# Layer-1 wide path: the one-hot row mask is held in the spare half of the segment-sum PSUM banks, and the Vector engine's step order is rearranged to suit

A Trainium2 kernel in raw Bass, reviewed for correctness before it was run.

## The reference

~~~python
import numpy as np
import jax
import jax.numpy as jnp
def _softmax(x, axis=-1):
    return jax.nn.softmax(x, axis=axis)
def _gelu(x):
    return jax.nn.gelu(x, approximate=True)
def _silu(x):
    return jax.nn.silu(x)
def _sigmoid(x):
    return jax.nn.sigmoid(x)
def _layernorm(x, axis=-1, eps=1e-05):
    m = jnp.mean(x, axis=axis, keepdims=True)
    v = jnp.var(x, axis=axis, keepdims=True)
    return (x - m) / jnp.sqrt(v + eps)
def _scatter_add(tgt, idx, src, axis=0):
    return tgt.at[idx].add(src)
def _segment_sum(src, seg, n):
    return jax.ops.segment_sum(src, seg, n)
kernel_name = 'mk_gnn_preln_d2_gnn_r8_c7384d'
def setup_inputs(seed: int=0):
    np.random.seed(seed)
    _w = jnp.asarray
    def _rec_inputs():
        import jax
        import jax.numpy as jnp
        _gk = jax.random.key(seed)
        x = -0.0009044 + 1 * jax.random.normal(jax.random.fold_in(_gk, 1), (12500, 16), jnp.float32)
        _s = jax.random.randint(jax.random.fold_in(_gk, 2), (200000,), 0, 12500, jnp.int32)
        _d = jax.random.randint(jax.random.fold_in(_gk, 3), (200000,), 0, 12500, jnp.int32)
        _loop = jnp.arange(12500, dtype=jnp.int32)
        src = jnp.concatenate([_s, _d, _loop])
        dst = jnp.concatenate([_d, _s, _loop])
        _o = jnp.argsort(dst, stable=True)
        src = src[_o]
        dst = dst[_o]
        edge_attr_16 = 0.000254407 + 0.99978 * jax.random.normal(jax.random.fold_in(_gk, 11), (412500, 16), jnp.float32)
        edge_attr_8 = -5.3897e-05 + 0.999841 * jax.random.normal(jax.random.fold_in(_gk, 12), (412500, 8), jnp.float32)
        node_vec1 = -0.00472126 + 0.997171 * jax.random.normal(jax.random.fold_in(_gk, 14), (12500, 1), jnp.float32)
        return (x, src, dst, edge_attr_16, edge_attr_8, node_vec1)
    x, src, dst, edge_attr_16, edge_attr_8, node_vec1 = _rec_inputs()
    def _L0_gnn_setup():
        import jax, jax.numpy as jnp
        import numpy as np
        N_NODES = 12500
        N_EDGES = 62500
        IND = 16
        OUT = 16
        EDGE_DIM = 16
        HID = IND * OUT
        BN_EPS = 1e-05
        key = jax.random.key(seed)
        ks = jax.random.split(key, 12)
        x = jax.random.normal(ks[0], (N_NODES, IND), dtype=jnp.float32)
        edge_index = jax.random.randint(ks[1], (2, N_EDGES), 0, N_NODES, dtype=jnp.int64)
        edge_attr = jax.random.normal(ks[2], (N_EDGES, EDGE_DIM), dtype=jnp.float32)
        W1 = jax.random.normal(ks[3], (EDGE_DIM, HID), dtype=jnp.float32) * (1.0 / np.sqrt(EDGE_DIM))
        b1 = jnp.zeros((HID,), dtype=jnp.float32)
        W2 = jax.random.normal(ks[4], (HID, HID), dtype=jnp.float32) * (1.0 / np.sqrt(HID))
        b2 = jnp.zeros((HID,), dtype=jnp.float32)
        root = jax.random.normal(ks[5], (IND, OUT), dtype=jnp.float32) * (1.0 / np.sqrt(IND))
        bias = jnp.zeros((OUT,), dtype=jnp.float32)
        gamma = jnp.ones((OUT,), dtype=jnp.float32)
        beta = jnp.zeros((OUT,), dtype=jnp.float32)
        return {'x': x, 'edge_index': edge_index, 'edge_attr': edge_attr, 'W1': W1, 'b1': b1, 'W2': W2, 'b2': b2, 'root': root, 'bias': bias, 'gamma': gamma, 'beta': beta}
    _L0_gnn_all = _L0_gnn_setup()
    _L0_gnn_in = {k: v for k, v in _L0_gnn_all.items() if k in ('W1', 'b1', 'W2', 'b2', 'root', 'bias', 'gamma', 'beta')}
    del _L0_gnn_all
    def _L1_gnn_setup():
        import jax, jax.numpy as jnp
        import numpy as np
        N_NODES = 12500
        N_EDGES = 400000
        D_NODE = 16
        D_EDGE = 8
        D_HIDDEN = 16
        key = jax.random.key(seed)
        ks = jax.random.split(key, 8)
        node_features = jax.random.normal(ks[0], (N_NODES, D_NODE), dtype=jnp.float32)
        edge_attr_e3nn = jax.random.normal(ks[1], (N_EDGES, D_EDGE), dtype=jnp.float32)
        node_attr_scalar_raw = jax.random.normal(ks[2], (N_NODES, 1), dtype=jnp.float32)
        W_msg_tp = jax.random.normal(ks[3], (D_NODE, D_EDGE, D_HIDDEN), dtype=jnp.float32)
        W_msg_lin = jax.random.normal(ks[4], (D_HIDDEN, D_HIDDEN), dtype=jnp.float32)
        W_upd_tp = jax.random.normal(ks[5], (D_NODE, D_HIDDEN, D_HIDDEN), dtype=jnp.float32)
        W_upd_lin = jax.random.normal(ks[6], (D_HIDDEN, D_NODE), dtype=jnp.float32)
        edge_index = jax.random.randint(ks[7], (2, N_EDGES), 0, N_NODES, dtype=jnp.int64)
        return {'node_features': node_features, 'edge_attr_e3nn': edge_attr_e3nn, 'node_attr_scalar_raw': node_attr_scalar_raw, 'W_msg_tp': W_msg_tp, 'W_msg_lin': W_msg_lin, 'W_upd_tp': W_upd_tp, 'W_upd_lin': W_upd_lin, 'edge_index': edge_index}
    _L1_gnn_all = _L1_gnn_setup()
    _L1_gnn_in = {k: v for k, v in _L1_gnn_all.items() if k in ('W_msg_tp', 'W_msg_lin', 'W_upd_tp', 'W_upd_lin')}
    del _L1_gnn_all
    return {'x': x, 'src': src, 'dst': dst, 'edge_attr_16': edge_attr_16, 'edge_attr_8': edge_attr_8, 'node_vec1': node_vec1, 'L0_gnn_W1': _L0_gnn_in['W1'], 'L0_gnn_b1': _L0_gnn_in['b1'], 'L0_gnn_W2': _L0_gnn_in['W2'], 'L0_gnn_b2': _L0_gnn_in['b2'], 'L0_gnn_root': _L0_gnn_in['root'], 'L0_gnn_bias': _L0_gnn_in['bias'], 'L0_gnn_gamma': _L0_gnn_in['gamma'], 'L0_gnn_beta': _L0_gnn_in['beta'], 'L1_gnn_W_msg_tp': _L1_gnn_in['W_msg_tp'], 'L1_gnn_W_msg_lin': _L1_gnn_in['W_msg_lin'], 'L1_gnn_W_upd_tp': _L1_gnn_in['W_upd_tp'], 'L1_gnn_W_upd_lin': _L1_gnn_in['W_upd_lin']}
def reference(x, src, dst, edge_attr_16, edge_attr_8, node_vec1, L0_gnn_W1, L0_gnn_b1, L0_gnn_W2, L0_gnn_b2, L0_gnn_root, L0_gnn_bias, L0_gnn_gamma, L0_gnn_beta, L1_gnn_W_msg_tp, L1_gnn_W_msg_lin, L1_gnn_W_upd_tp, L1_gnn_W_upd_lin):
    import jax
    import jax.numpy as jnp
    def _L0_gnn_ref(x, edge_index, edge_attr, W1, b1, W2, b2, root, bias, gamma, beta):
        import jax, jax.numpy as jnp
        import numpy as np
        N_NODES = 12500
        N_EDGES = 62500
        IND = 16
        OUT = 16
        EDGE_DIM = 16
        HID = IND * OUT
        BN_EPS = 1e-05
        n_nodes, ind = x.shape
        out_dim = root.shape[1]
        src, dst = (edge_index[0], edge_index[1])
        h = jax.nn.relu(edge_attr @ W1 + b1)
        w_edge = (h @ W2 + b2).reshape(-1, ind, out_dim)
        msgs = jnp.einsum('ei,eio->eo', x[src], w_edge)
        aggr = jax.ops.segment_sum(msgs, dst, num_segments=n_nodes)
        out = aggr + x @ root + bias
        mean = out.mean(axis=0)
        var = out.var(axis=0)
        out = (out - mean) / jnp.sqrt(var + BN_EPS) * gamma + beta
        return jax.nn.relu(out)
    def _L1_gnn_ref(node_features, edge_attr_e3nn, node_attr_scalar_raw, W_msg_tp, W_msg_lin, W_upd_tp, W_upd_lin, edge_index):
        import jax, jax.numpy as jnp
        import numpy as np
        N_NODES = 12500
        N_EDGES = 400000
        D_NODE = 16
        D_EDGE = 8
        D_HIDDEN = 16
        n_nodes = node_features.shape[0]
        row = edge_index[0]
        col = edge_index[1]
        norm_msg_tp = 1.0 / np.float32(np.sqrt(D_NODE * D_EDGE))
        norm_upd_tp = 1.0 / np.float32(np.sqrt(D_NODE * D_HIDDEN))
        norm_lin = 1.0 / np.float32(np.sqrt(D_HIDDEN))
        x_j = node_features[col]
        m = jnp.einsum('ei,ej,ijh->eh', x_j, edge_attr_e3nn, W_msg_tp) * norm_msg_tp
        m = jax.nn.silu(m)
        m = m @ W_msg_lin * norm_lin
        agg = jax.ops.segment_sum(m, row, num_segments=n_nodes)
        u = jnp.einsum('ni,nh,ihk->nk', node_features, agg, W_upd_tp) * norm_upd_tp
        u = jax.nn.silu(u)
        u = u @ W_upd_lin * norm_lin
        return node_features + u
    edge_index = jnp.stack([src, dst])
    h = jnp.maximum(_layernorm(x, axis=-1), 0.0)
    x = x + _L0_gnn_ref(h, edge_index, edge_attr_16, L0_gnn_W1, L0_gnn_b1, L0_gnn_W2, L0_gnn_b2, L0_gnn_root, L0_gnn_bias, L0_gnn_gamma, L0_gnn_beta)
    h = jnp.maximum(_layernorm(x, axis=-1), 0.0)
    x = x + _L1_gnn_ref(h, edge_attr_8, node_vec1, L1_gnn_W_msg_tp, L1_gnn_W_msg_lin, L1_gnn_W_upd_tp, L1_gnn_W_upd_lin, edge_index)
    return x
_drawn_inputs = setup_inputs
def setup_inputs(seed=0):
    import zlib
    import numpy as np
    out = dict(_drawn_inputs(seed))
    spreads = {'L0_gnn_b1': (0.0, 0.1),
     'L0_gnn_b2': (0.0, 0.1),
     'L0_gnn_bias': (0.0, 0.1),
     'L0_gnn_gamma': (1.0, 0.2),
     'L0_gnn_beta': (0.0, 0.1)}
    factors = {}
    for name, (base, spread) in spreads.items():
        noise = np.random.default_rng([zlib.crc32(name.encode()), seed]).standard_normal(out[name].shape)
        drawn = base * np.exp(spread * noise) if base else spread * noise
        out[name] = jnp.asarray(drawn.astype(out[name].dtype))
    for name, factor in factors.items():
        out[name] = (out[name] * factor).astype(out[name].dtype)
    return out
~~~

## The kernel before

This version passed the check below.

Parts that the change does not touch are left out, as marked.

~~~python
import math
from contextlib import ExitStack, contextmanager
import numpy as np
import concourse.bass as bass
from concourse import mybir
P = 128
D = 16
T = 8
GE = P * T
W = 2
WIDE = 4
ACT_TILES = 3
RING = 4
AHEAD = 3
TP = T - WIDE
TABLES = TP + 1
HR = P // D
HI = 2 * HR
LN_EPS = 1e-5
BN_EPS = 1e-5
f32, bf16, f32r = mybir.dt.float32, mybir.dt.bfloat16, mybir.dt.float32r
i32, i16 = mybir.dt.int32, mybir.dt.int16
ALU = mybir.AluOpType
ACT = mybir.ActivationFunctionType
X = mybir.AxisListType.X
# ... lines 26 to 59 left out
def semaphores(nc):
    held = []
    with ExitStack() as c:
        def sem(name):
            held.append(c.enter_context(nc.semaphore(name)))
# ... lines 65 to 67 left out
class Shapes:
    def __init__(self, n, e):
# ... lines 70 to 79 left out
        self.BP = T * self.NC
        self.LC = 2 * math.ceil(math.ceil(n / HI) / 4)
        self.LO = math.ceil(n / HI)
        assert self.LC <= 512 and HI * self.LO <= n + P
def build(nc, x, src, dst, ea16, ea8, W1, b1, W2, b2, root, bias, gamma, beta,
          Wmsg, Wmsg_lin, Wupd, Wupd_lin, out):
    S = Shapes(x.shape[0], src.shape[0])
    with ExitStack() as ctx:
        def sb(name, shape, dt, c=ctx):
            return c.enter_context(nc.sbuf_tensor(name, shape, dt))
# ... lines 90 to 92 left out
        k.rows = nc.dram_tensor("gather_rows", (S.N, 2 * D), f32, kind="Internal").ap()
        k.dst_rows = nc.dram_tensor("dst_rows", (S.G, GE), i16, kind="Internal").ap()
        k.src_rows = nc.dram_tensor("src_rows", (S.G, GE), i16, kind="Internal").ap()
        k.sums = [nc.dram_tensor(f"sums{t}", (S.N + P, D), f32, kind="Internal").ap()
                  for t in range(TABLES)]
        k.q_rows = nc.dram_tensor("q_rows", (P * S.BP, 3 * P), bf16, kind="Internal").ap()
        k.sums_all = nc.dram_tensor("sums_all", (S.N, D), f32, kind="Internal").ap()
# ... lines 100 to 105 left out
        k.weight25 = sb("weight25", [P, 1], f32)
        k.iota = sb("iota", [P, W * P], bf16)
        k.valid = sb("valid", [P, S.BP], f32)
        k.zeros = sb("zeros", [P, 512], f32)
# ... lines 110 to 144 left out
def setup(nc, S, k, sem, src, dst, x, W1, b1, W2, b2, root, bias, gamma, beta):
    G, chunks = S.G, S.chunks
    CH = len(chunks)
    with ExitStack() as c:
        def sb(name, shape, dt):
            return c.enter_context(nc.sbuf_tensor(name, shape, dt))
        def ps(name):
            return c.enter_context(nc.psum_tensor(name, [P, 4, P], f32))
# ... lines 153 to 167 left out
        ps_d = [ps(f"ps_d{i}") for i in range(2)]
        ps_s = [ps(f"ps_s{i}") for i in range(2)]
        tab_in = [[sem(f"tab_in{w}{i}") for i in range(CH)] for w in "ds"]
        rows_out = sem("rows_out")
# ... lines 172 to 209 left out
        def _(pool):
# ... lines 211 to 220 left out
            pool.affine_select(out=k.valid[:, :], in_=k.valid[:, :], compare_op=ALU.is_ge, fill=0.0,
                               base=S.N - 1, pattern=[[-P, S.BP]], channel_multiplier=-1).then_inc(cst, 1)
            pool.iota(iota_i[:, :], pattern=[[1, W * P]], base=0, channel_multiplier=0).then_inc(cst, 1)
            pool.iota(pidx_i[:, :], pattern=[[0, 1]], base=0, channel_multiplier=1).then_inc(cst, 1)
            pool.iota(k.weight[:, :].bitcast(i32), pattern=[[0, 1]], base=(187 << 23),
                      channel_multiplier=-(1 << 23)).then_inc(cst, 1)
            def permute(w, i, done):
# ... lines 228 to 243 left out
        def _(v):
            link = chain(v, dve)
            v.wait_ge(cst, 6)
            v.tensor_copy(k.iota[:, :], iota_i[:, :])
            v.memset(lohi[:, :, :], 0.0)
            link(v.tensor_copy(k.pidx[:, :], pidx_i[:, :]))
# ... lines 250 to 266 left out
            def spread_in(i):
                n = chunks[i][1]
                need(v, spread, i - 1)
                v.tensor_tensor(diag[i % 2][0:n, :, 0:n],
                                k.ident[0:n, 0:n].unsqueeze(1).broadcast_to([n, 4, n]),
                                vals[0:n, i, :].unsqueeze(2).broadcast_to([n, 4, n]), ALU.mult
                                ).then_inc(diag_ready, 1)
            def spread_out(i):
                g0, n = chunks[i]
                v.wait_ge(spread, i + 1)
                y = ps_s[i % 2]
                v.tensor_copy(k.first[:, g0:g0 + n], y[:, 0, 0:n])
                v.tensor_copy(k.first_node[:, g0:g0 + n], y[:, 2, 0:n])
# ... lines 280 to 285 left out
            def body(ch, s, use):
# ... lines 287 to 289 left out
                v.tensor_tensor(k.agg[:, bass.ds(ch * T, T), :], y[:, :, D:2 * D],
                                k.bias[:, :].unsqueeze(1).broadcast_to([P, T, D]), ALU.add
                                ).then_inc(lin.taken, 1)
            each(v, S.NC, body, head=2 + S.NC % 2)
# ... lines 294 to 324 left out
        def _(a):
# ... lines 326 to 343 left out
            for i, (g0, n) in enumerate(chunks):
                a.wait_ge(tr_s, i + 1)
                for h in range(2):
                    last = a.activation(k.src[:, g0:g0 + n, 4 * h:4 * h + 4],
                                        ps_s[h][:, :, 0:n].rearrange("p t g -> p g t"), ACT.Copy)
                last.then_inc(ev_s, 1)
        @block.tensor
        def _(pe):
# ... lines 352 to 355 left out
            for i, (g0, n) in enumerate(chunks):
                pe.wait_ge(s_flt, i + 1)
                need(pe, ev_s, i)
                for t in range(T):
                    last = pe.transpose(ps_s[t // 4][:, t % 4, 0:n], flt[1][i][:, t::T], k.ident[0:n, 0:n])
                last.then_inc(tr_s, 1)
                pe.wait_ge(d_flt, i + 1)
# ... lines 363 to 369 left out
            for i, (g0, n) in enumerate(chunks):
                pe.wait_ge(diag_ready, i + 1)
                need(pe, vals_out, i - 1)
                pe.matmul(ps_s[i % 2][:, :, 0:n], k.ones[0:n, :], diag[i % 2][0:n, :, 0:n],
                          start=True, stop=True).then_inc(spread, 1)
class NodesIn:
    def __init__(self, nc, S, k, sem, c):
        def sb(name, shape, dt):
            return c.enter_context(nc.sbuf_tensor(name, shape, dt))
# ... lines 379 to 428 left out
class Norm:
    def __init__(self, nc, S, sem, c, name):
        def sb(n, shape):
            return c.enter_context(nc.sbuf_tensor(f"{name}_{n}", shape, f32))
# ... lines 433 to 436 left out
    def vector(self, v, link, x, h):
        def over(t):
            return t[:, :].unsqueeze(2).broadcast_to(self.shape)
        link(v.tensor_reduce(self.mean[:, :], x[:, :, :], X, ALU.add))
        link(v.tensor_scalar_mul(self.mean[:, :], self.mean[:, :], 1.0 / D))
# ... lines 442 to 453 left out
class NodeLinear:
    def __init__(self, nc, S, sem, c, name, src, weights, width):
# ... lines 456 to 458 left out
        self.xT = [c.enter_context(nc.sbuf_tensor(f"{name}_xT{i}", [P, P], f32)) for i in range(2)]
        self.ps_t = [c.enter_context(nc.psum_tensor(f"{name}_pt{i}", [P, P], f32)) for i in range(2)]
        self.ring = 2 * self.pieces if self.pieces <= 2 else self.pieces
        self.out = [c.enter_context(nc.psum_tensor(f"{name}_po{i}", [P, self.cols], f32))
# ... lines 463 to 503 left out
def layer0(nc, S, k, sem, c, ea16, n_passes):
    G = S.G
    def sb(name, shape, dt):
        return c.enter_context(nc.sbuf_tensor(name, shape, dt))
    def ps(name, shape, dt=f32):
        return c.enter_context(nc.psum_tensor(name, shape, dt))
# ... lines 510 to 534 left out
    with nc.Fori(0, n_passes) as _:
        with nc.Block() as block:
# ... lines 537 to 562 left out
            def _(a):
# ... lines 564 to 567 left out
                def edges_hi(g, s, use):
                    a.wait_ge(ea_in[s], 16 * (use + 1))
                    need(a, q["e_turned"], g)
                    a.activation(ea_parts[:, :, 0:3, :],
                                 ea[s][:, :, :].unsqueeze(2).broadcast_to([P, T, 3, D]),
                                 ACT.Copy).then_inc(q["e_hi"], 1)
                def edges_mid(g):
                    a.wait_ge(q["e_res"], g + 1)
                    a.activation(ea_parts[:, :, 3:5, :],
                                 ea_res[:, :, :].unsqueeze(2).broadcast_to([P, T, 2, D]),
                                 ACT.Copy).then_inc(q["e_mid"], 1)
                def edges_T(g, s):
# ... lines 580 to 683 left out
            def _(v):
                link = chain(v, q["l0_dve"])
                set_windows(v, link, k, S.B, W)
                link(v.scalar_tensor_tensor(k.rel[:, :, :],
                                            k.win[:, :].unsqueeze(2).broadcast_to([P, G, T]), float(-P),
                                            k.dst[:, :, :], ALU.mult, ALU.add))
                def edges_res(g, s):
# ... lines 691 to 700 left out
                def unit(g, r, u, lap):
# ... lines 702 to 706 left out
                    v.tensor_tensor(prod[u % 2][:, :, :, :], ps_w[u][:, :, :, :],
                                    xg[r][:, 2 * u:2 * u + 2, 0:D].unsqueeze(2).broadcast_to([P, 2, D, D]),
                                    ALU.mult).then_inc(q["multiplied"], 1)
                def sum_unit(g, s, u):
# ... lines 711 to 728 left out
                def one_hot(g, s, tiles):
                    if tiles[0] == 0:
                        need(v, q["scattered"], g - 1)
                    for t in tiles:
                        last = v.tensor_scalar(hot[s][:, t, :], k.iota[:, :],
                                               k.rel[:, bass.ds(g, 1), t:t + 1].rearrange("p g t -> p (g t)"),
                                               None, ALU.is_equal)
# ... lines 736 to 778 left out
def between(nc, S, k, sem, c, Wmsg, Wmsg_lin, Wupd_lin):
    def sb(name, shape, dt=f32):
        return c.enter_context(nc.sbuf_tensor(name, shape, dt))
    bd_jh = sb("bd_jh", [P, T, P])
    bd_msg = sb("bd_msg", [P, T, P])
    J = Wmsg.shape[1]
    t0, sums, mean, var = sb("bn_t0", [P, S.BP, D]), sb("bn_s", [P, D]), sb("bn_m", [P, D]), sb("bn_v", [P, D])
    res = [sb(f"q_res{i}", [P, 4, P]) for i in range(2)]
    ps_m = c.enter_context(nc.psum_tensor("ps_m", [P, 2, D], f32))
# ... lines 788 to 816 left out
    def _(v):
        link = chain(v, n["bt_dve"])
        valid = k.valid[:, :].unsqueeze(2).broadcast_to([P, S.BP, D])
        def over(t):
            return t[:, :].unsqueeze(1).broadcast_to([P, S.BP, D])
        agg = k.agg[:, :, :]
        link(v.tensor_tensor(t0[:, :, :], agg, valid, ALU.mult))
# ... lines 824 to 847 left out
                y = lin.bank(s, j)[:, :].rearrange("p (b w) -> p b w", w=P)
                v.tensor_tensor(res[j][:, :, :], y, k.Q[:, bass.ds(b0, 4), 0, :],
                                ALU.subtract).then_inc(lin.taken, 1)
            for j in range(2):
                piece, b0 = c_ * 2 + j, c_ * T + 4 * j
                v.wait_ge(n["q_mid"], piece + 1)
                v.tensor_tensor(k.Q[:, bass.ds(b0, 4), 2, :], res[j][:, :, :],
                                k.Q[:, bass.ds(b0, 4), 1, :], ALU.subtract).then_inc(n["q_lo"], 1)
        each(v, S.NC, body, head=2 + S.NC % 2)
    @block.scalar
    def _(a):
        a.wait_ge(n["bd_in"], 16 * T)
        a.activation(bd_msg[:, :, :].rearrange("p b (h j) -> p b h j", j=J),
                     bd_jh[:, :, :].rearrange("p b (j h) -> p b h j", j=J),
                     ACT.Copy).then_inc(n["bd_turned"], 1)
        a.wait_ge(n["bn_var"], 1)
        a.activation(mean[:, :], var[:, :], ACT.Sqrt).then_inc(n["bn_sd"], 1)
        norm.scalar(a)
        def parts(c_, s, use):
            if not isinstance(c_, int) or c_ + 1 < S.NC:
                lin.copy(a, c_ + 1, 1 - s)
            for j in range(2):
                piece, b0 = c_ * 2 + j, c_ * T + 4 * j
                a.wait_ge(lin.done, piece + 1)
                y = lin.bank(s, j)[:, :].rearrange("p (b w) -> p b w", w=P)
                a.activation(k.Q[:, bass.ds(b0, 4), 0, :], y, ACT.Copy).then_inc(n["q_hi"], 1)
            for j in range(2):
                piece, b0 = c_ * 2 + j, c_ * T + 4 * j
                a.wait_ge(lin.taken, piece + 1)
                a.activation(k.Q[:, bass.ds(b0, 4), 1, :], res[j][:, :, :], ACT.Copy).then_inc(n["q_mid"], 1)
        lin.copy(a, 0, 0)
        each(a, S.NC, parts, head=3 - S.NC % 2, tail=1)
    @block.tensor
    def _(pe):
        for r in range(2):
            pe.wait_ge(n["bn_part"], r + 1)
            pe.matmul(ps_m[:, r, :], k.ones[:, :], sums[:, :], start=True, stop=True).then_inc(n["bn_sum"], 1)
        pe.wait_ge(n["bd_turned"], 1)
        pe.wait_ge(n["h1_ready"], 1)
        lin.tensor(pe, k.ident[:, :])
def layer1(nc, S, k, sem, c, ea8, n_passes):
    G, J = S.G, ea8.shape[1]
    NORM = float(1.0 / np.float32(np.sqrt(D * J)))
    def sb(name, shape, dt):
        return c.enter_context(nc.sbuf_tensor(name, shape, dt))
    def ps(name, shape, dt=f32):
        return c.enter_context(nc.psum_tensor(name, shape, dt))
    ea = [sb(f"e8_{s}", [P, T, J], f32) for s in range(2)]
    dst_row = [sb(f"dst_row{s}", [P, GE], i16) for s in range(2)]
    src_row = [sb(f"src_row{s}", [P, TP, P], i16) for s in range(2)]
    hotT = [sb(f"hotT{s}", [P, GE], bf16) for s in range(2)]
    same = [sb(f"same{s}", [P, TP, P], bf16) for s in range(2)]
    q_win = [sb(f"q_win{s}", [P, 3 * P], bf16) for s in range(2)]
    node_id = sb("node_id", [P, G], f32)
    prod = [sb(f"prod1_{s}", [P, 4, D, J], f32) for s in range(2)]
    pre = [sb(f"pre{s}", [P, T, D], f32) for s in range(2)]
    msg = [sb(f"msg1_{s}", [P, T, D], f32) for s in range(2)]
    msg_res = sb("msg1_res", [P, TP, D], f32)
    NP = 3 * D + 1
    parts = [sb(f"parts1_{s}", [P, TP, 3 * (D + 1)], bf16) for s in range(2)]
    halves = [sb(f"halves{s}", [P, WIDE, D, 2], f32r) for s in range(2)]
    def part_of(s, a):
        return parts[s][:, :, :].rearrange("p t (f a) -> p t f a", a=3)[:, :, 0:D, a]
    total = [sb(f"total{s}", [P, TP, D], f32) for s in range(2)]
    gap = sb("gap", [P, G, TP], f32)
    row_f = [sb(f"row_f{s}", [P, TP], f32) for s in range(2)]
    row = [sb(f"row{s}", [P, TP], i32) for s in range(2)]
    ps_q = [ps(f"ps_q1{u}", [P, 4, D, J]) for u in range(2)]
    ps_s = [ps(f"ps_s1{s}", [P, T, 64]) for s in range(2)]
    iota_col = sb("iota_col", [P, 2 * S.LC], i16)
    src_i = sb("src_int", [P, G, WIDE], i32)
    src_col = sb("src_col", [P, G, WIDE], f32)
    minus_col = sb("minus_col", [P, G, WIDE], f32)
    square = sb("square", [P, ACT_TILES, 2 * S.LC], bf16)
    src_r = sb("src_r", [P, G, WIDE], f32)
    mask_r = sb("mask_r", [P, WIDE, HI], f32)
    hot_col = [sb(f"hot_col{s}", [P, WIDE, 2, S.LC], f32r) for s in range(2)]
    placed = [sb(f"placed{s}", [P, WIDE, HI, D, 2], f32r) for s in range(2)]
    acc = sb("acc_wide", [P, 4, S.LC], f32)
    ps_wide = ps("ps_wide", [P, 4, 512])
    names = ("l1_dve l1_tables hotT_ready same_ready gathered mult1 red1 silu_ready n_hi n_res n_mid n_lo "
             "summed total_ready rowf_ready row_ready scatters_begun "
             "half_hi half_lo mask_ready col_ready squared col_ready_act place_ready wide_done acc_added").split()
    q = {n: sem(n) for n in names}
    in_sems = {n: [sem(f"{n}{s}") for s in range(2)] for n in ("e8_in", "drow_in", "srow_in", "win_in")}
    added = [sem(f"sum_added{t}") for t in range(TP)]
    weights_set, tables_dve, iota_set = sem("weights_set"), sem("tables_dve"), sem("iota_set")
    with ExitStack() as c_:
        first_windows(nc, k, sem, c_, "l1", k.first_node)
    with nc.Block() as block:
        @block.gpsimd
        def _(pool):
            pool.iota(iota_col[:, :], pattern=[[1, 2 * S.LC]], base=0, channel_multiplier=0).then_inc(iota_set, 1)
            pool.wait_ge(iota_set, 1)
        @block.vector
        def _(v):
            link = chain(v, tables_dve)
            v.memset(acc[:, :, :], 0.0)
            v.tensor_scalar(gap[:, :, :], k.src[:, :, 0:TP], k.trash[:, 0:1], None, ALU.subtract)
            link(v.tensor_copy(src_i[:, :, :], k.src[:, :, TP:]))
            link(v.tensor_scalar(src_i[:, :, :], src_i[:, :, :], int(math.log2(HI)), None,
                                 ALU.arith_shift_right))
            link(v.tensor_copy(src_col[:, :, :], src_i[:, :, :]))
            v.tensor_scalar_mul(minus_col[:, :, :], src_col[:, :, :], -1.0)
            link(v.scalar_tensor_tensor(src_r[:, :, :], src_col[:, :, :], float(-HI), k.src[:, :, TP:],
                                        ALU.mult, ALU.add))
            for s in range(2):
                v.tensor_copy(parts[s][:, :, 3 * D:NP], k.weight[:, :].unsqueeze(1).broadcast_to([P, TP, 1])
                              ).then_inc(weights_set, 1)
            v.wait_ge(weights_set, 2)
    with nc.Fori(0, n_passes) as _:
        with nc.Block() as block:
            @block.sync
            def _(sp):
                sp.wait_ge(q["l1_tables"], 1)
                def load(g, s, use):
                    e0 = min(g * GE, S.E - GE) if isinstance(g, int) else g * GE
                    need(sp, q["mult1"], (g - 1) * 2)
                    need(sp, q["hotT_ready"], g - 1)
                    need(sp, q["same_ready"], g - 1)
                    need(sp, q["gathered"], (g - 1) * 2)
                    at = sp.value_load(k.win_i[0:1, bass.ds(g, 1)], min_val=0, max_val=P * (S.BP - 1))
                    sp.dma_start(q_win[s][:, :], k.q_rows[bass.ds(at, P), :]
                                 ).then_inc(in_sems["win_in"][s], 16)
                    sp.dma_start(ea[s][:, :, :].rearrange("p t f -> p (t f)"),
                                 ea8[bass.ds(e0, GE), :].rearrange("(p t) f -> p (t f)", t=T)
                                 ).then_inc(in_sems["e8_in"][s], 16)
                    sp.dma_start(dst_row[s][:, :],
                                 k.dst_rows[bass.ds(g, 1), :].broadcast_to([P, GE])
                                 ).then_inc(in_sems["drow_in"][s], 16)
                    sp.dma_start(src_row[s][:, 0:TP, :].rearrange("p t f -> p (t f)"),
                                 k.src_rows[bass.ds(g, 1), 0:TP * P].broadcast_to([P, TP * P])
                                 ).then_inc(in_sems["srow_in"][s], 16)
                each(sp, G, load, tail=2)
            @block.vector
            def _(v):
                link = chain(v, q["l1_dve"])
                set_windows(v, link, k, P * (S.BP - 1), P)
                link(v.tensor_scalar(node_id[:, :], k.win[:, :], k.pidx[:, 0:1], None, ALU.add))
                v.sem_inc(q["l1_tables"], 1)
                def one_hot(g, s, use):
                    v.wait_ge(in_sems["drow_in"][s], 16 * (use + 1))
                    need(v, q["gathered"], (g - 1) * 2)
                    v.tensor_scalar(hotT[s][:, :], dst_row[s][:, :], node_id[:, bass.ds(g, 1)], None,
                                    ALU.is_equal).then_inc(q["hotT_ready"], 1)
                def same_source(g, s, use):
                    v.wait_ge(in_sems["srow_in"][s], 16 * (use + 1))
                    need(v, q["summed"], g - 1)
                    for t in range(TP):
                        last = v.tensor_scalar(same[s][:, t, :], src_row[s][:, t, :],
                                               k.src[:, bass.ds(g, 1), t:t + 1].rearrange("p g t -> p (g t)"),
                                               None, ALU.is_equal)
                    last.then_inc(q["same_ready"], 1)
                def unit(g, s, u, use):
                    n = g * 2 + u
                    if u == 0:
                        v.wait_ge(in_sems["e8_in"][s], 16 * (use + 1))
                    v.wait_ge(q["gathered"], n + 1)
                    need(v, q["red1"], n - 1)
                    v.tensor_tensor(prod[u][:, :, :, :], ps_q[u][:, :, :, :],
                                    ea[s][:, 4 * u:4 * u + 4, :].unsqueeze(2).broadcast_to([P, 4, D, J]),
                                    ALU.mult).then_inc(q["mult1"], 1)
                def sum_unit(g, s, u):
                    n = g * 2 + u
                    v.wait_ge(q["mult1"], n + 1)
                    if u == 0:
                        need(v, q["silu_ready"], g - 1)
                    v.tensor_reduce(pre[s][:, 4 * u:4 * u + 4, :],
                                    prod[u][:, :, :, :], X,
                                    ALU.add).then_inc(q["red1"], 1)
                def residue(g, s):
                    v.wait_ge(q["n_hi"], g + 1)
                    need(v, q["n_lo"], g)
                    v.tensor_tensor(msg_res[:, :, :], msg[s][:, 0:TP, :], part_of(s, 0),
                                    ALU.subtract).then_inc(q["n_res"], 1)
                def half_low(g, s):
                    v.wait_ge(q["half_hi"], g + 1)
                    need(v, q["place_ready"], g - 1)
                    v.tensor_tensor(halves[s][:, :, :, 1], msg[s][:, TP:, :],
                                    halves[s][:, :, :, 0].bitcast(f32), ALU.subtract).then_inc(q["half_lo"], 1)
                def low(g, s):
                    v.wait_ge(q["n_mid"], g + 1)
                    v.tensor_tensor(part_of(s, 2), msg_res[:, :, :], part_of(s, 1),
                                    ALU.subtract).then_inc(q["n_lo"], 1)
                def columns(g, s):
                    need(v, q["wide_done"], g - 1)
                    for w in range(WIDE - ACT_TILES):
                        last = v.tensor_scalar(
                            hot_col[s][:, w, :, :].rearrange("p a b -> p (a b)"),
                            iota_col[:, :], src_col[:, bass.ds(g, 1), w], None, ALU.is_equal)
                    last.then_inc(q["col_ready"], 1)
                def place(g, s):
                    need(v, q["wide_done"], g - 1)
                    v.wait_ge(q["half_lo"], g + 1)
                    v.tensor_tensor(mask_r[:, :, :], k.iota[:, 0:HI].unsqueeze(1).broadcast_to([P, WIDE, HI]),
                                    src_r[:, bass.ds(g, 1), :].rearrange("p g w -> p (g w)")
                                    .unsqueeze(2).broadcast_to([P, WIDE, HI]), ALU.is_equal
                                    ).then_inc(q["mask_ready"], 1)
                    v.wait_ge(q["mask_ready"], g + 1)
                    v.tensor_tensor(
                        placed[s][:, :, :, :, :].rearrange("p w r f a -> p w r (f a)"),
                        mask_r[:, :, :].unsqueeze(3).broadcast_to([P, WIDE, HI, 2 * D]),
                        halves[s][:, :, :, :].bitcast(f32).rearrange("p w f a -> p w (f a)").unsqueeze(2)
                        .broadcast_to([P, WIDE, HI, 2 * D]), ALU.mult).then_inc(q["place_ready"], 1)
                def rows_to(g, s):
                    v.wait_ge(q["summed"], g + 1)
                    need(v, q["row_ready"], g - 1)
                    v.scalar_tensor_tensor(row_f[s][:, 0:TP], ps_s[s][:, 0:TP, D], k.weight25[:, 0:1],
                                           gap[:, bass.ds(g, 1), 0:TP].rearrange("p g t -> p (g t)"),
                                           ALU.is_lt, ALU.mult).then_inc(q["rowf_ready"], 1)
                one_hot(0, 0, 0)
                same_source(0, 0, 0)
                def body(g, s, use):
                    ahead = not isinstance(g, int)
                    unit(g, s, 0, use)
                    if ahead or g >= 1:
                        residue(g - 1, 1 - s)
                    sum_unit(g, s, 0)
                    if ahead or g + 1 < G:
                        one_hot(g + 1, 1 - s, use if s == 0 else use + 1)
                    unit(g, s, 1, use)
                    if ahead or g >= 1:
                        low(g - 1, 1 - s)
                        half_low(g - 1, 1 - s)
                    sum_unit(g, s, 1)
                    if ahead or g >= 2:
                        rows_to(g - 2, s)
                    if ahead or g >= 1:
                        place(g - 1, 1 - s)
                    if ahead or g >= 1:
                        columns(g - 1, 1 - s)
                    if ahead or g + 1 < G:
                        same_source(g + 1, 1 - s, use if s == 0 else use + 1)
                each(v, G, body, head=4, tail=2)
                residue(G - 1, 1)
                low(G - 1, 1)
                half_low(G - 1, 1)
                place(G - 1, 1)
                columns(G - 1, 1)
                rows_to(G - 2, 0)
                rows_to(G - 1, 1)
                v.wait_ge(q["wide_done"], G)
                v.tensor_tensor(acc[:, :, :], acc[:, :, :], ps_wide[:, :, 0:S.LC],
                                ALU.add).then_inc(q["acc_added"], 1)
                v.wait_ge(q["acc_added"], 1)
            @block.scalar
            def _(a):
                def silu(g, s):
                    a.wait_ge(q["red1"], g * 2 + 2)
                    need(a, q["n_res"], g - 1)
                    need(a, q["half_lo"], g - 1)
                    a.activation(msg[s][:, :, :], pre[s][:, :, :], ACT.Silu,
                                 scale=NORM).then_inc(q["silu_ready"], 1)
                def hi(g, s):
                    a.wait_ge(q["silu_ready"], g + 1)
                    need(a, q["summed"], g - 1)
                    a.activation(part_of(s, 0), msg[s][:, 0:TP, :], ACT.Copy).then_inc(q["n_hi"], 1)
                def half_high(g, s):
                    a.wait_ge(q["silu_ready"], g + 1)
                    need(a, q["place_ready"], g - 1)
                    a.activation(halves[s][:, :, :, 0], msg[s][:, TP:, :], ACT.Copy).then_inc(q["half_hi"], 1)
                def mid(g, s):
                    a.wait_ge(q["n_res"], g + 1)
                    a.activation(part_of(s, 1), msg_res[:, :, :], ACT.Copy).then_inc(q["n_mid"], 1)
                def total_out(g, s):
                    a.wait_ge(q["rowf_ready"], g + 1)
                    for t in range(TP):
                        need(a, added[t], 16 * (g - 1))
                    a.activation(total[s][:, 0:TP, :], ps_s[s][:, 0:TP, 0:D], ACT.Copy
                                 ).then_inc(q["total_ready"], 1)
                def rows_out(g, s):
                    a.activation(row[s][:, 0:TP], row_f[s][:, 0:TP], ACT.Identity, bias=k.trash[:, 0:1]
                                 ).then_inc(q["row_ready"], 1)
                def squares(g):
                    need(a, q["wide_done"], g - 1)
                    need(a, q["col_ready_act"], g)
                    for n in range(ACT_TILES):
                        last = a.activation(square[:, n, :], iota_col[:, :], ACT.Square,
                                            bias=minus_col[:, bass.ds(g, 1), WIDE - ACT_TILES + n])
                    last.then_inc(q["squared"], 1)
                def columns(g, s):
                    a.wait_ge(q["squared"], g + 1)
                    a.activation(hot_col[s][:, WIDE - ACT_TILES:, :, :].rearrange("p w a b -> p (w a b)"),
                                 square[:, :, :].rearrange("p w b -> p (w b)"), ACT.Relu,
                                 bias=k.ones[:, 0:1], scale=-1.0).then_inc(q["col_ready_act"], 1)
                def body(g, s, use):
                    silu(g, s)
                    hi(g, s)
                    half_high(g, s)
                    squares(g)
                    mid(g, s)
                    if not isinstance(g, int) or g >= 2:
                        total_out(g - 2, s)
                        rows_out(g - 2, s)
                    columns(g, s)
                each(a, G, body, head=4)
                total_out(G - 2, 0)
                rows_out(G - 2, 0)
                total_out(G - 1, 1)
                rows_out(G - 1, 1)
            @block.tensor
            def _(pe):
                pe.wait_ge(q["l1_tables"], 1)
                def gather(g, s, use):
                    pe.wait_ge(q["hotT_ready"], g + 1)
                    pe.wait_ge(in_sems["win_in"][s], 16 * (use + 1))
                    for u in range(2):
                        need(pe, q["mult1"], g * 2 + u - 1)
                        for w in range(4):
                            t = 4 * u + w
                            for part in range(3):
                                last = pe.matmul(ps_q[u][:, w, :, :].rearrange("p h j -> p (h j)"),
                                                 hotT[s][:, t * P:(t + 1) * P],
                                                 q_win[s][:, part * P:(part + 1) * P],
                                                 start=(part == 0), stop=(part == 2))
                        last.then_inc(q["gathered"], 1)
                def sum_rows(g, s):
                    pe.wait_ge(q["n_lo"], g + 1)
                    pe.wait_ge(q["same_ready"], g + 1)
                    need(pe, q["total_ready"], g - 1)
                    for t in range(TP):
                        for part in range(3):
                            n = D + 1 if part == 0 else D
                            last = pe.matmul(ps_s[s][:, t, 0:n], same[s][:, t, :],
                                             parts[s][:, t, :].rearrange("p (f a) -> p f a", a=3)[:, 0:n, part],
                                             start=(part == 0), stop=(part == 2), skip_group_check=True)
                    last.then_inc(q["summed"], 1)
                def sum_wide(g, s):
                    pe.wait_ge(q["place_ready"], g + 1)
                    pe.wait_ge(q["col_ready"], g + 1)
                    pe.wait_ge(q["col_ready_act"], g + 1)
                    for w in range(WIDE):
                        for part in range(2):
                            for r in range(2):
                                for a in range(2):
                                    last = pe.matmul(
# ... lines 1184 to 1186 left out
                                        start=isinstance(g, int) and g == 0 and w == 0 and part == 0,
                                        stop=isinstance(g, int) and g == G - 1 and w == WIDE - 1 and part == 1,
                                        skip_group_check=True)
                    last.then_inc(q["wide_done"], 1)
# ... lines 1191 to 1201 left out
            def _(pool):
                def scatter(g, s, use):
                    pool.wait_ge(q["row_ready"], g + 1)
                    pool.wait_ge(q["total_ready"], g + 1)
                    for t in range(TP):
                        need(pool, added[t], 16 * g)
# ... lines 1208 to 1216 left out
    with ExitStack() as c_:
        chunks = [(i, min(P, S.LO - i * P)) for i in range(math.ceil(S.LO / P))]
        turned = c_.enter_context(nc.sbuf_tensor("turned", [P, len(chunks), 2, P], f32))
# ... lines 1220 to 1236 left out
        def _(sp):
            table = k.sums[TP][0:HI * S.LO, :].rearrange("(c r) f -> c (r f)", r=HI)
            full, (i, n) = len(chunks) - 1, chunks[-1]
            sp.wait_ge(t_copied, len(pieces))
# ... lines 1241 to 1245 left out
def finish(nc, S, k, sem, c, Wupd, out):
    FP = 125
    FC = S.N * D // FP
    NLIN = float(1.0 / np.float32(np.sqrt(D)))
    NUPD = float(1.0 / np.float32(np.sqrt(D * D)))
    def sb(name, shape, dt=f32, c=c):
        return c.enter_context(nc.sbuf_tensor(name, shape, dt))
# ... lines 1253 to 1310 left out
    with ExitStack() as c_:
# ... lines 1312 to 1322 left out
        def _(v):
            def body(ch, s, use):
                for j in range(4):
# ... lines 1326 to 1329 left out
                    v.tensor_tensor(prod[j % 2][:, :, :, :],
                                    upd.bank(s, j)[:, :].rearrange("p (b h k) -> p b h k", b=2, h=D),
                                    k.agg[:, bass.ds(b0, 2), :].unsqueeze(3).broadcast_to([P, 2, D, D]),
                                    ALU.mult).then_inc(upd.taken, 1)
                    v.wait_ge(upd.taken, n + 1)
# ... lines 1335 to 1367 left out
_INS = ["x", "src", "dst", "edge_attr_16", "edge_attr_8", "L0_gnn_W1", "L0_gnn_b1", "L0_gnn_W2",
        "L0_gnn_b2", "L0_gnn_root", "L0_gnn_bias", "L0_gnn_gamma", "L0_gnn_beta", "L1_gnn_W_msg_tp",
        "L1_gnn_W_msg_lin", "L1_gnn_W_upd_tp", "L1_gnn_W_upd_lin"]
def kernel(**inputs):
# ... lines 1372 to 1377 left out
    for name in _INS:
        a = _np.ascontiguousarray(inputs[name])
        arrays[f"in_{name}"] = a
        args.append(nc.dram_tensor(f"in_{name}", a.shape, _mybir.dt.from_np(a.dtype), kind="ExternalInput").ap())
    out = nc.dram_tensor("out", inputs["x"].shape, _mybir.dt.float32, kind="ExternalOutput").ap()
# ... lines 1383 to 1386 left out
~~~

## The change

The row mask that `place` builds each group moves from its own SBUF tensor into the unused tile slots 4 to 7 of `ps_s[s]`. The large `placed` multiply then has one PSUM input and one SBUF input instead of two SBUF inputs, which keeps it off the read interface shared with GpSimd, and the SBUF tensor is freed. Because the mask now shares a bank with the segment sums, `place` waits for the bank's previous reader. `low`, which releases the next segment sum, moves behind `place`.

~~~diff
--- before.py
+++ after.py
@@ -919,9 +919,8 @@
     src_col = sb("src_col", [P, G, WIDE], f32)
     minus_col = sb("minus_col", [P, G, WIDE], f32)
     square = sb("square", [P, ACT_TILES, 2 * S.LC], bf16)
     src_r = sb("src_r", [P, G, WIDE], f32)
-    mask_r = sb("mask_r", [P, WIDE, HI], f32)
     hot_col = [sb(f"hot_col{s}", [P, WIDE, 2, S.LC], f32r) for s in range(2)]
     placed = [sb(f"placed{s}", [P, WIDE, HI, D, 2], f32r) for s in range(2)]
     acc = sb("acc_wide", [P, 4, S.LC], f32)
     ps_wide = ps("ps_wide", [P, 4, 512])
@@ -1038,16 +1037,18 @@
                     last.then_inc(q["col_ready"], 1)
                 def place(g, s):
                     need(v, q["wide_done"], g - 1)
                     v.wait_ge(q["half_lo"], g + 1)
-                    v.tensor_tensor(mask_r[:, :, :], k.iota[:, 0:HI].unsqueeze(1).broadcast_to([P, WIDE, HI]),
+                    need(v, q["total_ready"], g - 1)
+                    mask_r = ps_s[s][:, TP:TP + WIDE, 0:HI]
+                    v.tensor_tensor(mask_r, k.iota[:, 0:HI].unsqueeze(1).broadcast_to([P, WIDE, HI]),
                                     src_r[:, bass.ds(g, 1), :].rearrange("p g w -> p (g w)")
                                     .unsqueeze(2).broadcast_to([P, WIDE, HI]), ALU.is_equal
                                     ).then_inc(q["mask_ready"], 1)
                     v.wait_ge(q["mask_ready"], g + 1)
                     v.tensor_tensor(
                         placed[s][:, :, :, :, :].rearrange("p w r f a -> p w r (f a)"),
-                        mask_r[:, :, :].unsqueeze(3).broadcast_to([P, WIDE, HI, 2 * D]),
+                        mask_r.unsqueeze(3).broadcast_to([P, WIDE, HI, 2 * D]),
                         halves[s][:, :, :, :].bitcast(f32).rearrange("p w f a -> p w (f a)").unsqueeze(2)
                         .broadcast_to([P, WIDE, HI, 2 * D]), ALU.mult).then_inc(q["place_ready"], 1)
                 def rows_to(g, s):
                     v.wait_ge(q["summed"], g + 1)
@@ -1066,26 +1067,26 @@
                     if ahead or g + 1 < G:
                         one_hot(g + 1, 1 - s, use if s == 0 else use + 1)
                     unit(g, s, 1, use)
                     if ahead or g >= 1:
-                        low(g - 1, 1 - s)
                         half_low(g - 1, 1 - s)
                     sum_unit(g, s, 1)
                     if ahead or g >= 2:
                         rows_to(g - 2, s)
                     if ahead or g >= 1:
                         place(g - 1, 1 - s)
+                        low(g - 1, 1 - s)
                     if ahead or g >= 1:
                         columns(g - 1, 1 - s)
                     if ahead or g + 1 < G:
                         same_source(g + 1, 1 - s, use if s == 0 else use + 1)
                 each(v, G, body, head=4, tail=2)
                 residue(G - 1, 1)
+                half_low(G - 1, 1)
+                rows_to(G - 2, 0)
+                place(G - 1, 1)
                 low(G - 1, 1)
-                half_low(G - 1, 1)
-                place(G - 1, 1)
                 columns(G - 1, 1)
-                rows_to(G - 2, 0)
                 rows_to(G - 1, 1)
                 v.wait_ge(q["wide_done"], G)
                 v.tensor_tensor(acc[:, :, :], acc[:, :, :], ps_wide[:, :, 0:S.LC],
                                 ALU.add).then_inc(q["acc_added"], 1)
~~~

## The check

The check is the build for the chip, then a run in the instruction-level simulator with its race detector on. The run must end, and the outputs must be finite and agree with the reference within bounds. The ways it can end:

A. it passes
B. a data race: two accesses to the same memory (SBUF, PSUM or DRAM) that nothing orders, a PSUM bank conflict among them
C. a semaphore race: a wait that different increments can meet, or an increment or clear that is not ordered with a wait and can change what the wait sees
D. deadlock or hang: instructions wait on each other for ever, whether the build finds the cycle, the simulator stops, or the run times out
E. NaN or inf turns up in an output or on the way
F. wrong values: finite, but they differ from the reference by more than the check allows
G. a read of memory that was never written or still holds another tile's data, or an access out of bounds
H. the build refuses the kernel: no space, an operand or instruction that the hardware rules do not allow, or a check of the builder such as low-precision accumulation
I. the chip stops the program with an error

## The review, before the run

**Layout.** `ps_s[s]` is `[P, T, 64]` f32, which is 8 × 64 × 4 = 2048 bytes, exactly one bank. `sum_rows` writes tiles 0..3, columns 0..16. The mask takes `[:, TP:TP + WIDE, 0:HI]`, tiles 4..7, columns 0..15. The bytes are disjoint, but the bank is shared, so PE, ACT and DVE must all be kept apart on it. The PSUM budget is unchanged: 2 (`ps_q`) + 2 (`ps_s`) + 4 (`ps_wide`) = 8 banks.

**Mask write against the bank's previous users (highest risk).** `place(g, s)` follows group g-2 on the same bank.
- `need(v, q["total_ready"], g - 1)` is met when `total_out(g-2)` has finished, since `total_out(k)` brings the count to k+1.
- `total_out(g-2)` waited on `rowf_ready`, which waited on `summed`. The PE writes, the DVE read in `rows_to` and the ACT read are therefore all over.
- For g = 0 and 1 the bank has no earlier user in the same pass.

**Mask read against the next matmuls.** `sum_rows(g, s)` begins with `pe.wait_ge(q["n_lo"], g + 1)`. `low(g)` is now issued after `place(g)`, both in `body` and in the tail. DVE finishes in order, and `same_ready` already relies on this: only the last of four instructions increments it, yet it releases `src_row` for overwriting. PE thus cannot touch the bank before the multiply has read the mask. In the old order, with `low` first, this would have been a bank conflict; both places were moved.

**Other parity.** In the tail `place(G-1, 1)` can overlap `total_out` of the neighbouring group, but that uses the other bank.

**Deadlock.** In DVE `body(g)`, `place(g-1)` now waits for `total_out(g-3)`.
- That sits in ACT `body(g-1)`, behind `squares(g-1)` and `mid(g-1)`.
- `mid(g-1)` needs `residue(g-1)`, issued earlier in the same DVE body.
- `squares(g-1)` needs `sum_wide(g-3)`, which `place(g-1)` already required directly.
- `total_out(g-3)` needs `rows_to(g-3)`, from DVE `body(g-1)`.
- `sum_rows(g-1)` already required both `total_out(g-3)` and, through `squares`, `mid` and `low`, `sum_wide(g-3)`. Whatever the hidden PE order is, delaying `low` adds no PE cycle.
- Nothing between the old and new positions of `low(g-1)` waits on `n_lo >= g`. `rows_to(g-2)` needs only `low(g-2)`.

**Tail.** The order is `residue`, `half_low`, `rows_to(G-2, 0)`, `place(G-1, 1)`, `low`, `columns`, `rows_to(G-1, 1)`. `place(G-1)` needs `total_ready >= G-2`, met by `total_out(G-3)` inside ACT's last `body`. `rows_to(G-2)` needs `low(G-2)`, already issued. There is no wait on ACT's post-loop calls.

**Same-engine hazards.** The mask write-then-read still waits on `mask_ready`. `place(g)` waits for `half_lo >= g + 1`, which puts every earlier mask read behind it. `msg_res` is still guarded by `n_lo` and `n_mid`. `halves`, `placed` and `msg` keep their waits.

**Semaphore counts.** Each semaphore still gets the same increments as before. `total_ready` gains a waiter but no new incrementer.

**Operand rules.** The mask write is f32, the 4-byte dtype that the Trainium skill's "PSUM — Partial Sum Buffer" page requires of VectorE writes. The multiply has a single PSUM tensor input, within that page's limit of one. Its mask pattern has three free dims (4 step 64, 16 step 1, 32 step 0), the same number as the existing `halves` operand. `mask_r` is already an AP, so `mask_r.unsqueeze(3)` is valid.

**Written bits.** The same page says that VectorE writes leave the bits alone and that `first_mm` clears bits, not data. Each mask element is rewritten before it is read, no matmul accumulates on tiles 4..7, and every `sum_rows` tile opens with `start=(part == 0)`. The read covers exactly the bytes written.

**Numerics.** The mask holds exact 0.0 and 1.0 in f32, so the products are unchanged.

The place that deserves the least trust is the shared bank's hand-over from the multiply in `place` to `sum_rows`, which rests on `low` being later in DVE order. It holds in both the loop and the tail.

Chances: A 0.89, B 0.04, C 0.01, D 0.02, E 0.005, F 0.01, G 0.01, H 0.01, I 0.005.

Forecast: A

## The result

The version passed the check. It also gave the right result on a Trainium2 chip.

## An earlier try

An earlier version of this change failed with a data race:

~~~text
PsumBankConflict: PSUM bank conflict (core 0): DVE WRITE(ps_s10) and the earlier PE WRITE(ps_s10) both use PSUM bank 2, partitions 0-31, and nothing orders them: the earlier instruction is PE instruction #45307 and engine DVE is only synchronized with PE instructions through #45295. Two engines may not access one 2048-byte PSUM bank within the same 32-partition quadrant at the same time, reads included and whether or not their bytes overlap (here partitions 0-127 on PE and 0-127 on DVE): the bank is one single-ported RAM per partition and the hardware does not arbitrate. On trn2 the NEFF runs to completion and NRT reports TRAINIUM_NC_ERROR_TYPE_PSUM_COLLISION (NRT_EXEC_COMPLETED_WITH_ERR, code 1004), a colliding read can return corrupted data and a colliding Activation or DVE write is mostly dropped; measured for every pairing of a PE write, an Activation read or write and a DVE read or write in one block, clean across quadrants and across banks. Order the two with a semaphore wait, or put them on different banks. (neuron-cc's scheduler fences such pairs, in a pass concourse does not run; Tile serializes the accesses to each PSUM bank.)
[cut]
~~~

From that version to this one:

~~~diff
--- before.py
+++ after.py
@@ -1032,19 +1032,20 @@
                     need(v, q["wide_done"], g - 1)
                     for w in range(WIDE - ACT_TILES):
                         last = v.tensor_scalar(
                             hot_col[s][:, w, :, :].rearrange("p a b -> p (a b)"),
                             iota_col[:, :], src_col[:, bass.ds(g, 1), w], None, ALU.is_equal)
                     last.then_inc(q["col_ready"], 1)
                 def place(g, s):
                     need(v, q["wide_done"], g - 1)
                     v.wait_ge(q["half_lo"], g + 1)
-                    mask_r = ps_s[1 - s][:, TP:TP + WIDE, 0:HI]
+                    need(v, q["total_ready"], g - 1)
+                    mask_r = ps_s[s][:, TP:TP + WIDE, 0:HI]
                     v.tensor_tensor(mask_r, k.iota[:, 0:HI].unsqueeze(1).broadcast_to([P, WIDE, HI]),
                                     src_r[:, bass.ds(g, 1), :].rearrange("p g w -> p (g w)")
                                     .unsqueeze(2).broadcast_to([P, WIDE, HI]), ALU.is_equal
                                     ).then_inc(q["mask_ready"], 1)
                     v.wait_ge(q["mask_ready"], g + 1)
                     v.tensor_tensor(
                         placed[s][:, :, :, :, :].rearrange("p w r f a -> p w r (f a)"),
                         mask_r.unsqueeze(3).broadcast_to([P, WIDE, HI, 2 * D]),
                         halves[s][:, :, :, :].bitcast(f32).rearrange("p w f a -> p w (f a)").unsqueeze(2)
@@ -1061,36 +1062,36 @@
                     ahead = not isinstance(g, int)
                     unit(g, s, 0, use)
                     if ahead or g >= 1:
                         residue(g - 1, 1 - s)
                     sum_unit(g, s, 0)
                     if ahead or g + 1 < G:
                         one_hot(g + 1, 1 - s, use if s == 0 else use + 1)
                     unit(g, s, 1, use)
                     if ahead or g >= 1:
-                        low(g - 1, 1 - s)
                         half_low(g - 1, 1 - s)
                     sum_unit(g, s, 1)
                     if ahead or g >= 2:
                         rows_to(g - 2, s)
                     if ahead or g >= 1:
                         place(g - 1, 1 - s)
+                        low(g - 1, 1 - s)
                     if ahead or g >= 1:
                         columns(g - 1, 1 - s)
                     if ahead or g + 1 < G:
                         same_source(g + 1, 1 - s, use if s == 0 else use + 1)
                 each(v, G, body, head=4, tail=2)
                 residue(G - 1, 1)
+                half_low(G - 1, 1)
+                rows_to(G - 2, 0)
+                place(G - 1, 1)
                 low(G - 1, 1)
-                half_low(G - 1, 1)
-                place(G - 1, 1)
                 columns(G - 1, 1)
-                rows_to(G - 2, 0)
                 rows_to(G - 1, 1)
                 v.wait_ge(q["wide_done"], G)
                 v.tensor_tensor(acc[:, :, :], acc[:, :, :], ps_wide[:, :, 0:S.LC],
                                 ALU.add).then_inc(q["acc_added"], 1)
                 v.wait_ge(q["acc_added"], 1)
             @block.scalar
             def _(a):
                 def silu(g, s):
                     a.wait_ge(q["red1"], g * 2 + 2)
~~~

## Which parts matter

Each of these was run through the same check:

- the change without its part at lines 923 to 923 (from `mask_r = sb("mask_r", [P, WIDE, HI], f32)`) of the kernel before: passed the check
- the change without its part at lines 1049 to 1049 (from `mask_r[:, :, :].unsqueeze(3).broadcast_to([P, WIDE, HI, 2 * D]),`) of the kernel before: passed the check

## Why

`ps_s[s]` is `[P, T, 64]` f32: 8 × 64 × 4 = 2048 bytes, one PSUM bank. `sum_rows` writes tiles 0 to 3 and the mask takes tiles 4 to 7, so no byte is shared. The bank still is. The tool message printed above counts any two accesses by different engines in one bank and quadrant that nothing orders as a conflict, "whether or not their bytes overlap". The change therefore rests on two hand-overs.

**Earlier users of the bank to the mask write.** Before group g, the bank served group g-2: PE wrote the sums, DVE read them in `rows_to`, ACT read them in `total_out`. The new line `need(v, q["total_ready"], g - 1)` waits for `total_out(g-2)`. That call waited on `rowf_ready`, and `rows_to(g-2)` had waited on `summed`, so one wait covers all three.

Without it, nothing in the code shown orders `total_out(g-2)` before the mask write. In ACT's `body(g)`, `total_out(g-2)` comes after `hi` and `half_high`, and their `n_hi` and `half_hi` are all that DVE waits for from that body before `place(g)`; `mid(g)` is waited for in `low(g)`, which now comes after. An ACT read would then be unordered with a DVE write (not run).

**Mask read to the next matmuls.** `sum_rows(g, s)` starts at `pe.wait_ge(q["n_lo"], g + 1)`, and `low(g)` raises `n_lo`. `low` now follows `place` both in `body` and in the tail. VectorE's queue is in order, so the multiply's read of the mask precedes the increment. With the mask in `ps_s[s]` and `low` still in front, `n_lo` would let PE into the bank while DVE uses it (not run).

**What the earlier try shows.** It put group g's mask in `ps_s[1 - s]`, the bank of group g-1, kept `low` first and had no `total_ready` wait.
- In the loop, `rows_to(g-1)` came just before `place(g)` and waited for `sum_rows(g-1)`, so PE was ordered. ACT was ordered too: `total_out(g-1)` stands behind `mid(g+1)`, which needs `residue(g+1)`, issued by DVE after `place(g)`.
- In the tail, `place(G - 1, 1)` came before `rows_to(G - 2, 0)`. It wrote `ps_s[0]` with no wait seen for `sum_rows(G-2)`.

That fits the report of a DVE write against an earlier PE write on `ps_s10`. The gap between #45295 and #45307 is twelve, the number of matmuls in one `sum_rows`, if waits are not numbered. The message names no group, so placing it in the tail is a reading of the code.

**No deadlock.** In DVE's `body(g)`, `rows_to(g-2)` and then `place(g-1)` come before `low(g-1)`. `place(g-1)` waits for `total_out(g-3)`, in ACT's `body(g-1)` behind `mid(g-1)`. `mid(g-1)` needs `residue(g-1)`, earlier in the same DVE body. `total_out(g-3)` also needs `rows_to(g-3)`, one DVE body before. In the tail, `place(G-1)` needs `total_out(G-3)`, inside ACT's last `body`.

**Operands and numbers.** The mask is f32, the multiply has one PSUM tensor input, and 0.0 and 1.0 are exact. Each mask is rewritten before it is read.

**What is not settled.** The two runs with a part left out concern the unused SBUF tensor and the spelling `mask_r[:, :, :]` against `mask_r`. They show that neither matters and say nothing of ordering. No run isolates the `total_ready` wait, the place of `low`, or the moved `rows_to(G - 2, 0)`. With the mask in the group's own bank, the code gives no need for that last move.

## On a chip

The version was also run on a Trainium2 chip and gave the right result. By the Trainium skill's page "PSUM — Partial Sum Buffer", colliding reads near the edge of the overlap can return wrong data even without the error, so one good run proves less than the two waits do. Whether the change gains any time on the chip rests on nothing shown.

## The review in hindsight

The forecast was right. The step that decided it was treating the bank, not the bytes, as the shared thing: "The bytes are disjoint, but the bank is shared, so PE, ACT and DVE must all be kept apart on it." From there the review followed `total_ready` back through `rowf_ready` to `summed`, and `n_lo` forward to `sum_rows`, in both the loop and the tail. Those are the hand-overs that the code supports, and the earlier try shows that the detector does enforce the bank rule on this tensor.

The review walked the tail separately and checked that `place(G-1)` meets its wait inside ACT's last `body`. It did not say whether moving `rows_to(G - 2, 0)` ahead of `place` is needed. In this version it appears not to be, while, if the failure was in the tail as read above, in the earlier try that order left `place(G - 1, 1)` with no wait seen for `sum_rows(G-2)`. It also left the consequence of dropping the `total_ready` wait unworked; that would have shown why the line is there. Neither gap affects the result.

## What to carry to other kernels

When scratch data moves into the spare part of a PSUM bank, list every engine that uses the bank, reads included, and find the wait on each side, because disjoint bytes do not keep engines from colliding. Trace the straight-line code after the loop on its own: an order that the loop body gets from a neighbouring step can be missing there. Where an existing increment is what lets another engine into the bank, check that it is issued after the last new use of the bank and is attached to an engine instruction, whose increment fires on completion, not to a sequencer-only one, unless a wait for that use or an explicit drain on its engine stands before it.
